# A change to a kernel

A Trainium2 kernel in raw Bass. Each change is traced through the code before it is run; then its result is given, and at the end why.

## The kernel

This version passes the check below. Parts that the changes do not touch are left out, as marked.

~~~python
from contextlib import ExitStack
import concourse.bass as bass
from concourse import mybir
F32 = mybir.dt.float32
BF16 = mybir.dt.bfloat16
F16 = mybir.dt.float16
U32 = mybir.dt.uint32
ALU = mybir.AluOpType
ACT = mybir.ActivationFunctionType
AX = mybir.AxisListType
P = 128
NEG = -1.0e30
# ... lines 13 to 15 left out
def build(nc, x, ctx_in, w, u, Wa, Wp, w_std, w_rec, Wi, bi, Wf, bf, ln_scale, gate_w, w_gate, w_up,
          w_down, out, NB=None, NE=None):
    B, T, D = x.shape
    H = w_std.shape[0]
    R = 8
    DH = D // H
    DS = DH - R
    KC = D // P
    E = gate_w.shape[1]
# ... lines 25 to 28 left out
    nb, ne = NB or B, NE or E
# ... lines 30 to 35 left out
    WSC = 256.0
# ... lines 37 to 39 left out
    with ExitStack() as whole:
        def sem(name):
            return whole.enter_context(nc.semaphore(name))
        def sbw(name, shape, dt=F32):
            return whole.enter_context(nc.sbuf_tensor(name, shape, dt))
        ps = whole.enter_context(nc.psum_tensor("ps", [P, 8, 512], F32))
        counts = sbw("counts", [P, E], U32)
        with ExitStack() as ctx:
            def sb(name, shape, dt=F32):
                return ctx.enter_context(nc.sbuf_tensor(name, shape, dt))
# ... lines 50 to 58 left out
            eps5 = sb("eps5", [P, 1])
            eps6 = sb("eps6", [P, 1])
# ... lines 61 to 70 left out
            zc = sb("zc", [P, KC, T])
# ... lines 72 to 88 left out
            ex = sb("ex", [P, KC, T])
            vT = sb("vT", [P, KC, T])
            gg = sb("gg", [P, KC, T])
            cc = sb("cc", [P, KC, T])
            gv = sb("gv", [P, KC, T])
# ... lines 94 to 103 left out
            qs = sb("qs", [P, KC, T])
            ks = sb("ks", [P, KC, T])
            vs = sb("vs", [P, D])
# ... lines 107 to 124 left out
            Lt = sb("Lt", [P, T])
            Rt = sb("Rt", [P, 4, T])
# ... lines 127 to 133 stand in the diff
            fe = sb("fe", [H, T])
# ... lines 135 to 138 left out
            fm = sb("fm", [H, T])
            efm = sb("efm", [H, T])
            dm = sb("dm", [P, 4, 4, T])
# ... lines 142 to 148 stand in the diff
            hrs = sb("hrs", [P, H])
            hn = sb("hn", [P, H, DH])
# ... lines 151 to 155 left out
            er = sb("er", [P, E])
            top = sb("top", [P, 8])
            er2 = sb("er2", [P, E])
            sel = sb("sel", [P, E])
            selb = sb("selb", [P, E], BF16)
# ... lines 161 to 167 stand in the diff
            kept = sb("kept", [P, E])
            key = sb("key", [P, E])
            key2 = sb("key2", [P, E])
            key3 = sb("key3", [P, E])
# ... lines 172 to 175 left out
            wpair = sb("wpair", [P, 8])
            junk = sb("junk", [P, 8, E])
            pos = sb("pos", [P, E])
            pair = sb("pair", [P, 8, 2], U32)
# ... lines 180 to 182 left out
            x1_ready = sem("x1_ready")
# ... lines 184 to 188 left out
            act_step = sem("act_step")
            dve_step = sem("dve_step")
# ... lines 191 to 206 left out
            e_ready = sem("e_ready")
# ... lines 208 to 218 left out
            q_ps = sem("q_ps")
# ... lines 220 to 226 stand in the diff
            nmT_ready = sem("nmT_ready")
            st_ps = sem("st_ps")
            p_ready = sem("p_ready")
# ... lines 230 to 234 left out
            kT2_free = sem("kT2_free")
            kT2_ready = sem("kT2_ready")
# ... lines 237 to 242 left out
            fm_ready = sem("fm_ready")
# ... lines 244 to 246 left out
            spread_ready = sem("spread_ready")
            l_ps = sem("l_ps")
            d_ready = sem("d_ready")
            qk_ps = sem("qk_ps")
            cm_ready = sem("cm_ready")
            vc_ps = sem("vc_ps")
            vc_ready = sem("vc_ready")
# ... lines 254 to 258 left out
            hvar_ready = sem("hvar_ready")
            hrs_ready = sem("hrs_ready")
            hn_ready = sem("hn_ready")
            x3_ready = sem("x3_ready")
            x3_go = sem("x3_go")
# ... lines 264 to 280 left out
            masks_ready = sem("masks_ready")
# ... lines 282 to 315 stand in the diff
            block = ctx.enter_context(nc.Block())
# ... lines 317 to 380 left out
            def _(pool):
# ... lines 382 to 456 left out
                pool.sem_inc(vT_free, 1)
# ... lines 458 to 468 stand in the diff
                    pool.wait_ge(ctx_used, 1)
                    pool.sem_inc(ctx_used, -1)
                    pool.tensor_tensor(cc[:, :, 1:T], cc[:, :, 1:T], sq_[:, :, 0:T - 1], ALU.add).then_inc(den_ready, 1)
                def hold_ctx():
                    pool.tensor_copy(vTk[:, :, :], vT[:, :, :]).then_inc(pool_step, 1)
# ... lines 474 to 483 left out
                def second_residual():
                    pool.wait_ge(hn_ready, 1)
                    pool.sem_inc(hn_ready, -1)
                    pool.tensor_tensor(hw[:, :], hn[:, :, :].rearrange("p h d -> p (h d)"), lnsc[:, :], ALU.mult).then_inc(pool_step, 1)
# ... lines 488 to 491 left out
                    pool.tensor_tensor(x3[:, :], x2[:, :], hw[:, :], ALU.add).then_inc(x3_ready, 1)
# ... lines 493 to 499 stand in the diff
                    pool.wait_ge(pool_step, 1)
                    pool.sem_inc(pool_step, -1)
                    pool.tensor_scalar(key3[:, :], key3[:, :], ROUND, None, ALU.add)
                    pool.tensor_tensor(kept[:, :], kept[:, :], sel[:, :], ALU.mult)
                    pool.tensor_tensor(key2[:, :], key2[:, :], slot1[:, :], ALU.add).then_inc(pool_step, 1)
                    pool.wait_ge(pool_step, 1)
                    pool.sem_inc(pool_step, -1)
                    pool.tensor_scalar(key3[:, :], key3[:, :], ROUND, 1.0 - P * COLS, ALU.subtract, ALU.mult).then_inc(pool_step, 1)
                    pool.wait_ge(pool_step, 1)
                    pool.sem_inc(pool_step, -1)
                    pool.tensor_tensor(key[:, :], key2[:, :], key3[:, :], ALU.add).then_inc(pool_step, 1)
                    pool.wait_ge(pool_step, 1)
                    pool.sem_inc(pool_step, -1)
                    pool.tensor_tensor(key2[:, :], key[:, :], kept[:, :], ALU.mult).then_inc(key_ready, 1)
                def make_pairs():
# ... lines 515 to 521 stand in the diff
                    pool.tensor_scalar(miss[:, :], miss[:, :], -1.0, None, ALU.add)
                    pool.tensor_scalar(tok_f[:, :], tok_f[:, :], float(T), None, ALU.add).then_inc(pool_step, 1)
                    pool.wait_ge(pool_step, 1)
                    pool.sem_inc(pool_step, -1)
                    pool.tensor_tensor(slotf[:, :], miss[:, :], keys[:, :], ALU.add).then_inc(pool_step, 1)
# ... lines 527 to 531 left out
                def store_pairs():
                    for k in range(8):
                        pool.indirect_dma_start(out=slot_d[:, :], out_offset=bass.IndirectOffsetOnAxis(ap=slots[:, k:k + 1], axis=0),
                                                in_=pair[:, k, :], in_offset=None).then_inc(pairs_stored, 16)
                pool.wait_ge(tabs_ready, 1)
                pool.sem_inc(tabs_ready, -1)
                pool.wait_ge(scratch_set, 80)
# ... lines 539 to 569 stand in the diff
                step(nb + 2, ahead=False, attn=False, mlstm=False)
                step(nb + 3, ahead=False, attn=False, mlstm=False, route=False)
                pairs_done(nb)
# ... lines 573 to 575 left out
            def _(act):
# ... lines 577 to 592 left out
                def rstd_of(n, eps):
# ... lines 594 to 599 left out
                def exp_k():
                    act.wait_ge(kT_ps, 1)
                    act.sem_inc(kT_ps, -1)
                    act.activation(ex[:, :, :].rearrange("p k t -> p (k t)"), ps[:, KT_BANK, :], ACT.Exp,
                                   bias=nshift[:, :]).then_inc(e_ready, 1)
                def vT_copy():
# ... lines 606 to 610 left out
                    act.activation(vT[:, :, :].rearrange("p k t -> p (k t)"), ps[:, CT_BANK, :], ACT.Copy).then_inc(vT_ready, 1)
                def xnT_copy():
                    act.wait_ge(xnT_ps, 1)
                    act.sem_inc(xnT_ps, -1)
                    act.activation(xnT[:, :, :].rearrange("p k t -> p (k t)"), ps[:, XN_BANK, :], ACT.Copy).then_inc(xnT_ready, 1)
# ... lines 616 to 630 stand in the diff
                    act.activation(nmT[:, :], ps[:, NM_BANK, 0:T], ACT.Copy).then_inc(nmT_ready, 1)
                def exps(r):
                    return act.activation(pT[:, r, :, :].rearrange("p c t -> p (c t)"), ps[:, S_BANK + r, :], ACT.Exp)
                def row_sum_inverse():
                    act.wait_ge(sum_ps, 1)
                    act.sem_inc(sum_ps, -1)
# ... lines 637 to 642 stand in the diff
                    act.sem_inc(qT_ps, -1)
                    act.activation(qT[:, :, :].rearrange("p k t -> p (k t)"), ps[:, QT_BANK, :], ACT.Copy).then_inc(qT_ready, 1)
                def log_gates():
                    act.wait_ge(g_ps, 1)
                    act.sem_inc(g_ps, -1)
                    act.activation(ig[:, :], ps[0:H, G_BANK, 0:T], ACT.Identity, bias=gbias[0:H, :])
                    act.activation(fg[:, :], ps[32:32 + H, G_BANK, 0:T], ACT.Identity, bias=gbias[32:32 + H, :]).then_inc(act_step, 1)
                    act.wait_ge(act_step, 1)
                    act.sem_inc(act_step, -1)
# ... lines 652 to 654 left out
                    act.activation(fe[:, :], fa[:, :], ACT.Exp, scale=-1.0).then_inc(act_step, 1)
                    act.wait_ge(act_step, 1)
                    act.sem_inc(act_step, -1)
                    act.activation(fl[:, :], fe[:, :], ACT.Ln, bias=1.0).then_inc(lf_parts, 1)
                def efm_part():
                    act.wait_ge(fm_ready, 1)
                    act.sem_inc(fm_ready, -1)
                    act.activation(efm[:, :], fm[:, :], ACT.Exp, scale=-1.0).then_inc(efm_ready, 1)
# ... lines 663 to 673 stand in the diff
                    act.wait_ge(vc_ps, 1)
                    act.sem_inc(vc_ps, -1)
                    act.activation(vc[:, :, 0:DH - 1], ps[:, VC_BANK, :].rearrange("p (h d) -> p h d", h=H)[:, :, 0:DH - 1],
                                   ACT.Copy).then_inc(vc_ready, 1)
                def hT_copy():
                    act.wait_ge(hT_ps, 1)
                    act.sem_inc(hT_ps, -1)
                    act.activation(hT[:, :, :].rearrange("p c t -> p (c t)"), ps[:, HT_BANK, :], ACT.Copy).then_inc(hT_ready, 1)
                def raw_heads():
                    return ps[:, HB_BANK:HB_BANK + 2, 0:8 * (DH + 1)].rearrange("p b (h e) -> p b h e", e=DH + 1)
# ... lines 684 to 690 stand in the diff
                       .then_inc(hsq_ready, 1)
# ... lines 692 to 698 stand in the diff
                def zT_copy(i):
                    act.wait_ge(zT_ps, 1)
                    act.sem_inc(zT_ps, -1)
                    act.activation(zT[:, :, :].rearrange("p k t -> p (k t)"), ps[:, ZT_BANK, :], ACT.Copy).then_inc(zT_ready, 1)
                    act.dma_start(z_d[bass.ds(i * P, P), :], zn[:, :]).then_inc(zn_stored, 16)
                def router_exp():
                    act.wait_ge(nmx_ready, 1)
                    act.sem_inc(nmx_ready, -1)
                    act.activation(er[:, :], ps[:, R_BANK, 0:E], ACT.Exp, bias=nmx[:, :]).then_inc(er_ready, 1)
                def x1_copy():
                    act.wait_ge(x1_go, 1)
# ... lines 710 to 771 stand in the diff
                step(0, attn=False, mlstm=False, route=False, pairs=False)
                step(1, mlstm=False, route=False, pairs=False)
                step(2, route=False, pairs=False)
                step(3, pairs=False)
                with act.Fori(4, nb) as j:
# ... lines 777 to 782 left out
            def _(pe):
# ... lines 784 to 789 left out
                def k_turn():
                    pe.wait_ge(kn_ready, 1)
                    pe.sem_inc(kn_ready, -1)
                    turn(KT_BANK, lambda c: kn[:, c * P:(c + 1) * P], kT_ps)
# ... lines 794 to 797 left out
                def y_turn():
                    pe.wait_ge(y_ready, 1)
                    pe.sem_inc(y_ready, -1)
                    turn(YT_BANK, lambda c: yy[:, c, :], yT_ps)
                def xn_turn():
                    pe.wait_ge(xn_ready, 1)
                    pe.sem_inc(xn_ready, -1)
                    turn(XN_BANK, lambda c: xn[:, c * P:(c + 1) * P], xnT_ps)
# ... lines 806 to 816 left out
                def v():
                    for k in range(KC):
                        m = pe.matmul(ps[:, V_BANK, :], xnT[:, k, :], wv[:, k, :], start=(k == 0), stop=(k == KC - 1))
                    m.then_inc(v_ps, 1)
# ... lines 821 to 837 left out
                def scores_turned():
                    masks(S_BANK, mask_st)
                    for c in range(4):
                        for r in range(4):
                            pe.matmul(ps[:, S_BANK + r, c * T:(c + 1) * T], ks[32 * r:32 * r + 32, c, :],
                                      qs[32 * r:32 * r + 32, c, :], start=False, stop=False, skip_group_check=True)
# ... lines 844 to 849 left out
                def row_sums():
                    for r in range(4):
                        m = pe.matmul(ps[32 * r:32 * r + 32, SUM_BANK, :], onesf[:, 0:DH],
                                      pT[:, r, :, :].rearrange("p c t -> p (c t)"), start=True, stop=True)
                    m.then_inc(sum_ps, 1)
                def weighted_v():
# ... lines 856 to 861 left out
                def project():
                    pe.wait_ge(oT_ready, 1)
                    pe.sem_inc(oT_ready, -1)
                    for k in range(KC):
                        m = pe.matmul(ps[:, PR_BANK, :], oT[:, k, :], wp[:, k, :], start=(k == 0), stop=(k == KC - 1))
                    m.then_inc(att_ps, 1)
# ... lines 868 to 881 left out
                def spread_gates():
                    pe.matmul(ps[:, LT_BANK, 0:T], sel_l[:, :], a17[:, :], start=True, stop=True).then_inc(lt_ps, 1)
# ... lines 884 to 896 left out
                def centre():
                    for c in range(4):
                        m = pe.matmul(ps[:, VC_BANK, c * P:(c + 1) * P], kT2[:, c, :], cmat[:, :], start=True, stop=True)
                    m.then_inc(vc_ps, 1)
                def head_sums():
                    for c in range(4):
                        for r in range(4):
                            m = pe.matmul(ps[32 * r:32 * r + 32, HT_BANK, c * T:(c + 1) * T], vc[:, 4 * c + r, :],
                                          cm[:, r, c, :], start=True, stop=True)
                    m.then_inc(hT_ps, 1)
                def max_back():
                    pe.wait_ge(efm_ready, 1)
                    pe.sem_inc(efm_ready, -1)
                    pe.transpose(ps[:, EN_BANK, EN_COL:EN_COL + H], efm[:, :], ident[0:H, 0:H])
# ... lines 911 to 918 left out
                def z_turn():
                    pe.wait_ge(zn_ready, 1)
                    pe.sem_inc(zn_ready, -1)
                    turn(ZT_BANK, lambda c: zn[:, c * P:(c + 1) * P], zT_ps)
                def router():
                    pe.wait_ge(zT_ready, 1)
                    pe.sem_inc(zT_ready, -1)
                    for k in range(KC):
                        m = pe.matmul(ps[:, R_BANK, 0:E], zT[:, k, :], gw[:, k, :], start=(k == 0), stop=(k == KC - 1))
                    m.then_inc(rl_ps, 1)
                def places():
                    pe.wait_ge(sel_ready, 1)
                    pe.sem_inc(sel_ready, -1)
                    pe.matmul(ps[:, R_BANK, 64:64 + E], ustrict[:, :], selb[:, :], start=True, stop=False)
# ... lines 933 to 960 stand in the diff
                        scores()
                    if mlstm:
# ... lines 963 to 1015 stand in the diff
                step(1, mlstm=False, route=False, pairs=False)
                step(2, route=False, pairs=False)
                step(3, pairs=False)
                with pe.Fori(4, nb) as j:
                    step(j)
# ... lines 1021 to 1028 left out
            def _(dve):
# ... lines 1030 to 1088 left out
                def past_weights():
                    dve.wait_ge(g_ready, 1)
                    dve.sem_inc(g_ready, -1)
                    dve.tensor_tensor_scan(flat(sq_), flat(dtab), flat(gg), 0.0, ALU.mult, ALU.add).then_inc(past_ready, 1)
# ... lines 1093 to 1101 stand in the diff
                def add_past_ctx():
                    dve.tensor_tensor(cv[:, :, 1:T], cv[:, :, 1:T], sp_[:, :, 0:T - 1], ALU.add).then_inc(dve_step, 1)
                    dve.wait_ge(dve_step, 1)
                    dve.sem_inc(dve_step, -1)
                def wkv_inverse():
                    dve.wait_ge(den_ready, 1)
                    dve.sem_inc(den_ready, -1)
                    dve.reciprocal(rden[:, :, :], cc[:, :, :]).then_inc(dve_step, 1)
                    dve.wait_ge(dve_step, 1)
                    dve.sem_inc(dve_step, -1)
                def wkv_ratio():
                    dve.tensor_tensor(yy[:, :, :], cv[:, :, :], rden[:, :, :], ALU.mult).then_inc(y_ready, 1)
                def first_residual():
                    dve.wait_ge(yT_ps, 1)
                    dve.sem_inc(yT_ps, -1)
# ... lines 1117 to 1123 stand in the diff
                def row_max():
                    dve.wait_ge(s_ps, 1)
                    dve.sem_inc(s_ps, -1)
                    dve.tensor_reduce(nm[:, :].rearrange("p (r j) -> p r j", r=4)[:, :, 0:4],
                                      ps[:, S_BANK:S_BANK + 4, :].rearrange("p r (c t) -> p r c t", c=4), AX.X, ALU.max,
                                      negate=True).then_inc(nm_ready, 1)
                def divide_by_row_sums():
                    dve.wait_ge(o_ps, 1)
                    dve.sem_inc(o_ps, -1)
# ... lines 1133 to 1139 stand in the diff
                    dve.wait_ge(dve_step, 1)
                    dve.sem_inc(dve_step, -1)
                def gate_sums():
# ... lines 1143 to 1153 left out
                    dve.tensor_tensor_scan(cmx[:, :], onesf[0:H, :], a17[0:H, :], -3.0e38, ALU.mult, ALU.max).then_inc(dve_step, 1)
                    dve.wait_ge(dve_step, 1)
                    dve.sem_inc(dve_step, -1)
                    dve.tensor_scalar(nx17[0:H, :], cmx[:, :], -1.0, None, ALU.mult).then_inc(m_ready, 1)
# ... lines 1158 to 1164 stand in the diff
                def wide(t, n):
                    return t[:, :].unsqueeze(2).to_broadcast([P, H, n])
                def normalizer():
                    dve.wait_ge(nabs_ready, 1)
                    dve.sem_inc(nabs_ready, -1)
# ... lines 1170 to 1176 stand in the diff
                    dve.wait_ge(hsq_ready, 1)
                    dve.sem_inc(hsq_ready, -1)
# ... lines 1179 to 1202 stand in the diff
                    dve.sem_inc(zn_stored, -16)
                    norm(3, x3[:, :], zn[:, :], zn_ready)
                def router_max():
                    dve.wait_ge(rl_ps, 1)
                    dve.sem_inc(rl_ps, -1)
                    dve.tensor_reduce(nmx[:, :], ps[:, R_BANK, 0:E], AX.X, ALU.max, negate=True).then_inc(nmx_ready, 1)
                def choose():
                    dve.wait_ge(er_ready, 1)
                    dve.sem_inc(er_ready, -1)
                    dve.max(top[:, :], er[:, :]).then_inc(dve_step, 1)
                    dve.wait_ge(dve_step, 1)
                    dve.sem_inc(dve_step, -1)
                    dve.match_replace(er2[:, :], top[:, :], er[:, :], -1.0).then_inc(dve_step, 1)
                    dve.wait_ge(dve_step, 1)
# ... lines 1217 to 1242 stand in the diff
                    dve.tensor_reduce(wpair[:, :], junk[:, :, :], AX.X, ALU.add).then_inc(keys_ready, 1)
                def step(j, ahead=True, attn=True, mlstm=True, route=True, pairs=True):
# ... lines 1245 to 1302 stand in the diff
                dve.wait_ge(scale_parts, 1)
# ... lines 1304 to 1369 left out
            def sb(name, shape, dt=F32):
                return ctx.enter_context(nc.sbuf_tensor(name, shape, dt))
# ... lines 1372 to 1781 left out
~~~

## The check

Each version is built for the chip and then run in the instruction-level simulator with its race detector on. The run must end, and the outputs must be finite and agree with the reference within bounds. A version can fail by a data race, a semaphore race, a deadlock, NaN or inf, wrong values, a read of memory that it has not written, or a refusal by the build. The simulator fills memory that was never written with NaN and refuses most reads of bytes that still belong to an earlier tile.

## Change 1, to the kernel above

~~~diff
--- before.py
+++ after.py
@@ -127,7 +127,6 @@
             hT = sb("hT", [P, 4, T])
             nabs = sb("nabs", [P, H])
             hvar2 = sb("hvar2", [P, H])
-            hsc = sb("hsc", [P, H])
             ig = sb("ig", [H, T])
             fg = sb("fg", [H, T])
             fa = sb("fa", [H, T])
@@ -142,7 +141,7 @@
             cm = sb("cm", [P, 4, 4, T])
             enT = sb("enT", [P, H])
             nrm = sb("nrm", [P, H])
-            rn = sb("rn", [P, H])
+            nrm2 = sb("nrm2", [P, H])
             hsq = sb("hsq", [P, H, DH])
             hvar = sb("hvar", [P, H])
             hlv = sb("hlv", [P, H])
@@ -161,7 +160,6 @@
             selacc = sb("selacc", [P, E], BF16)
             s8 = sb("s8", [P, 1])
             r8 = sb("r8", [P, 1])
-            wsel = sb("wsel", [P, E])
             slot1 = sb("slot1", [P, E])
             trash = sb("trash", [P, 1])
             tok_f = sb("tok_f", [P, 1])
@@ -220,7 +218,6 @@
             k_ps = sem("k_ps")
             v_ps = sem("v_ps")
             qk_ready = sem("qk_ready")
-            v_ready = sem("v_ready")
             s_ps = sem("s_ps")
             nm_ready = sem("nm_ready")
             nmT_ps = sem("nmT_ps")
@@ -282,34 +279,38 @@
             zeros_ready = sem("zeros_ready")
             tab_parts = sem("tab_parts")
             scale_parts = sem("scale_parts")
+            gv_ready = sem("gv_ready")
             vT_free = sem("vT_free")
-            places_taken = sem("places_taken")
-            yT_free = sem("yT_free")
-            ld_free = sem("ld_free")
-            KT_BANK = 2
-            CT_BANK = 1
-            YT_BANK = 1
-            XN_BANK = 0
-            Q_BANK = 2
+            cc_ready = sem("cc_ready")
+            qk0_taken = sem("qk0_taken")
+            qk3_taken = sem("qk3_taken")
+            d0_taken = sem("d0_taken")
+            sum_free = sem("sum_free")
+            en_taken = sem("en_taken")
+            KT_BANK = 0
+            CT_BANK = 7
+            YT_BANK = 3
+            XN_BANK = 3
+            Q_BANK = 5
             K_BANK = 0
-            V_BANK = 6
-            S_BANK = 0
-            NM_BANK = 6
-            SUM_BANK = 7
+            V_BANK = 1
+            S_BANK = 4
+            NM_BANK = 2
+            SUM_BANK = 2
             O_BANK = 4
-            PR_BANK = 5
-            QT_BANK = 7
-            G_BANK = 4
-            RT_BANK = 4
-            LT_BANK = 5
+            PR_BANK = 4
+            QT_BANK = 3
+            G_BANK = 0
+            RT_BANK = 3
+            LT_BANK = 0
             LD_BANK = 4
             QK_BANK = 0
-            VC_BANK = 5
+            VC_BANK = 1
             HT_BANK = 2
-            EN_BANK = 3
-            HB_BANK = 6
-            ZT_BANK = 6
-            R_BANK = 7
+            EN_BANK = 5
+            HB_BANK = 2
+            ZT_BANK = 1
+            R_BANK = 6
             EN_COL = 0
             blank = pT[:, :, :, :].rearrange("p a b t -> p (a b t)")[:, 0:2 * SLOTS // P].bitcast(U32)
             wraw = dm[:, :, :, :].rearrange("p a b t -> p (a b t)")
@@ -458,11 +459,11 @@
                 pool.sem_inc(kT2_free, 1)
                 pool.sem_inc(const_ready, 3)
                 def weigh_gg():
+                    pool.wait_ge(e_ready, 1)
+                    pool.sem_inc(e_ready, -1)
                     pool.tensor_tensor(gg[:, :, :], gam[:, :, :], ex[:, :, :], ALU.mult).then_inc(g_ready, 1)
                 def weigh_cc():
-                    pool.wait_ge(e_ready, 1)
-                    pool.sem_inc(e_ready, -1)
-                    pool.tensor_tensor(cc[:, :, :], zc[:, :, :], ex[:, :, :], ALU.mult)
+                    pool.tensor_tensor(cc[:, :, :], zc[:, :, :], ex[:, :, :], ALU.mult).then_inc(cc_ready, 1)
                 def add_past_weights():
                     pool.wait_ge(past_ready, 1)
                     pool.sem_inc(past_ready, -1)
@@ -493,7 +494,6 @@
                 def make_keys():
                     pool.wait_ge(pos_ready, 1)
                     pool.sem_inc(pos_ready, -1)
-                    pool.tensor_scalar(wsel[:, :], er[:, :], r8[:, :], 1.0 / WSC, ALU.mult, ALU.mult)
                     pool.tensor_scalar(kept[:, :], pos[:, :], float(CAP), None, ALU.is_lt)
                     pool.tensor_scalar(key3[:, :], pos[:, :], 0.5 - P / 2, 1.0 / P, ALU.add, ALU.mult)
                     pool.tensor_scalar(key2[:, :], pos[:, :], float(COLS), None, ALU.mult).then_inc(pool_step, 1)
@@ -515,7 +515,7 @@
                     pool.wait_ge(keys_ready, 1)
                     pool.sem_inc(keys_ready, -1)
                     pool.tensor_scalar(miss[:, :], keys[:, :], 0.0, trash[:, :], ALU.is_equal, ALU.mult)
-                    pool.tensor_copy(pair[:, :, 1].bitcast(F32), wpair[:, :])
+                    pool.tensor_scalar(pair[:, :, 1].bitcast(F32), wpair[:, :], r8[:, :], 1.0 / WSC, ALU.mult, ALU.mult)
                     pool.tensor_copy(pair[:, :, 0], tok_f[:, :].to_broadcast([P, 8])).then_inc(pool_step, 1)
                     pool.wait_ge(pool_step, 1)
                     pool.sem_inc(pool_step, -1)
@@ -539,31 +539,31 @@
                 pool.sem_inc(scratch_set, -80)
                 def pairs_done(n):
                     pool.wait_ge(pairs_stored, n * (16 * 8))
-                def step(j, ahead=True, attn=True, mlstm=True, route=True, pairs=True):
-                    if ahead:
+                def step(j, ahead=True, attn=True, mlstm=True, route=True, pairs=True, again=True):
+                    if ahead:
+                        weigh_gg()
                         weigh_cc()
-                        weigh_gg()
+                    if pairs:
+                        make_keys()
                     if route:
                         second_residual()
                     if ahead:
                         add_past_weights()
                     if pairs:
+                        if again:
+                            pairs_done(j - 4)
+                        make_pairs()
                         store_pairs()
                     if attn:
                         spread_ctx()
-                    if route:
-                        make_keys()
-                    if pairs:
-                        pairs_done(j - 3)
-                    if route:
-                        make_pairs()
                     if ahead:
                         hold_ctx()
                 step(0, attn=False, mlstm=False, route=False, pairs=False)
                 step(1, mlstm=False, route=False, pairs=False)
                 step(2, route=False, pairs=False)
                 step(3, pairs=False)
-                with pool.Fori(4, nb) as j:
+                step(4, again=False)
+                with pool.Fori(5, nb) as j:
                     step(j)
                 step(nb, ahead=False)
                 step(nb + 1, ahead=False, attn=False)
@@ -616,15 +616,15 @@
                 def q_copy():
                     act.wait_ge(q_ps, 1)
                     act.sem_inc(q_ps, -1)
-                    act.activation(qs[:, :, :].rearrange("p k t -> p (k t)"), ps[:, Q_BANK, :], ACT.Copy).then_inc(qk_ready, 1)
+                    act.activation(qs[:, :, :].rearrange("p k t -> p (k t)"), ps[:, Q_BANK, :], ACT.Copy)
                 def k_copy():
                     act.wait_ge(k_ps, 1)
                     act.sem_inc(k_ps, -1)
-                    act.activation(ks[:, :, :].rearrange("p k t -> p (k t)"), ps[:, K_BANK, :], ACT.Copy)
+                    act.activation(ks[:, :, :].rearrange("p k t -> p (k t)"), ps[:, K_BANK, :], ACT.Copy).then_inc(qk_ready, 1)
                 def v_copy():
                     act.wait_ge(v_ps, 1)
                     act.sem_inc(v_ps, -1)
-                    act.activation(vs[:, :], ps[:, V_BANK, :], ACT.Copy).then_inc(v_ready, 1)
+                    act.activation(vs[:, :], ps[:, V_BANK, :], ACT.Copy)
                 def nmT_copy():
                     act.wait_ge(nmT_ps, 1)
                     act.sem_inc(nmT_ps, -1)
@@ -637,6 +637,7 @@
                     act.activation(lsum[:, :], ps[:, SUM_BANK, :], ACT.Ln).then_inc(act_step, 1)
                     act.wait_ge(act_step, 1)
                     act.sem_inc(act_step, -1)
+                    act.sem_inc(sum_free, 1)
                     act.activation(rinv[:, :], lsum[:, :], ACT.Exp, scale=-1.0).then_inc(rinv_ready, 1)
                 def qT_copy():
                     act.wait_ge(qT_ps, 1)
@@ -663,11 +664,11 @@
                 def rt_copy():
                     act.wait_ge(rt_ps, 1)
                     act.sem_inc(rt_ps, -1)
-                    act.activation(Rt[:, :, :].rearrange("p c t -> p (c t)"), ps[:, RT_BANK, :], ACT.Copy)
+                    act.activation(Rt[:, :, :].rearrange("p c t -> p (c t)"), ps[:, RT_BANK, :], ACT.Copy).then_inc(spread_ready, 1)
                 def lt_copy():
                     act.wait_ge(lt_ps, 1)
                     act.sem_inc(lt_ps, -1)
-                    act.activation(Lt[:, :], ps[:, LT_BANK, 0:T], ACT.Copy).then_inc(spread_ready, 1)
+                    act.activation(Lt[:, :], ps[:, LT_BANK, 0:T], ACT.Copy)
                 def exp_log_d(r):
                     return act.activation(dm[:, r, :, :].rearrange("p c t -> p (c t)"), ps[:, LD_BANK + r, :], ACT.Exp)
                 def centred_copy():
@@ -684,7 +685,7 @@
                 def head_squares():
                     act.wait_ge(raw_ps, 1)
                     act.sem_inc(raw_ps, -1)
-                    act.activation(enT[:, :], ps[:, EN_BANK, EN_COL:EN_COL + H], ACT.Identity, bias=eps6[:, :])
+                    act.activation(enT[:, :], ps[:, EN_BANK, EN_COL:EN_COL + H], ACT.Identity, bias=eps6[:, :]).then_inc(en_taken, 1)
                     act.activation(nabs[:, :].rearrange("p (b h) -> p b h", b=2), raw_heads()[:, :, :, DH], ACT.Abs)\
                        .then_inc(nabs_ready, 1)
                     act.activation(hsq[:, :, :].rearrange("p (b h) d -> p b h d", b=2), raw_heads()[:, :, :, 0:DH], ACT.Square)\
@@ -692,7 +693,7 @@
                 def head_rstd():
                     act.wait_ge(hvar_ready, 1)
                     act.sem_inc(hvar_ready, -1)
-                    act.activation(hlv[:, :], hvar2[:, :], ACT.Ln, scale=1.0 / DH, bias=eps6[:, :]).then_inc(act_step, 1)
+                    act.activation(hlv[:, :], hvar2[:, :], ACT.Ln).then_inc(act_step, 1)
                     act.wait_ge(act_step, 1)
                     act.sem_inc(act_step, -1)
                     act.activation(hrs[:, :], hlv[:, :], ACT.Exp, scale=-0.5).then_inc(hrs_ready, 1)
@@ -710,62 +711,55 @@
                     act.sem_inc(x1_go, -1)
                     act.activation(x1[:, :], x1n[:, :], ACT.Copy).then_inc(x1_ready, 1)
                 def step(j, ahead=True, attn=True, mlstm=True, route=True, pairs=True):
-                    if route:
-                        hT_copy()
-                    if mlstm:
-                        centred_copy()
                     if ahead:
                         rstd_of(0, eps5)
                     if route:
-                        head_squares()
+                        act.wait_ge(l_ps, 1)
+                        act.sem_inc(l_ps, -1)
+                        exp_log_d(0).then_inc(d0_taken, 1)
+                        for r in (2, 3, 1):
+                            exp_log_d(r).then_inc(d_ready, 1)
                     if ahead:
                         exp_k()
                     if attn:
                         xnT_copy()
+                    if pairs:
+                        router_exp()
+                    if route:
+                        hT_copy()
+                        head_squares()
+                    if ahead:
+                        vT_copy()
                     if route:
                         head_rstd()
-                    if ahead:
-                        vT_copy()
+                    if mlstm:
+                        centred_copy()
+                        rstd_of(2, eps5)
+                    if attn:
+                        x1_copy()
+                        q_copy()
+                        k_copy()
+                        v_copy()
                     if route:
                         rstd_of(3, eps5)
                     if mlstm:
-                        rstd_of(2, eps5)
-                    if attn:
-                        k_copy()
-                        q_copy()
-                    if route:
-                        zT_copy(j - 3)
-                    if mlstm:
                         qT_copy()
+                        log_gates()
                     if attn:
                         nmT_copy()
-                    if mlstm:
-                        log_gates()
-                    if route:
-                        router_exp()
+                    if ahead:
+                        rstd_of(1, eps5)
+                    if route:
+                        zT_copy(j - 3)
                     if attn:
-                        x1_copy()
                         act.wait_ge(st_ps, 1)
                         act.sem_inc(st_ps, -1)
-                        for r in range(4):
-                            a = exps(r)
-                        a.then_inc(p_ready, 1)
-                        v_copy()
+                        for r in (3, 2, 1):
+                            exps(r)
+                        exps(0).then_inc(p_ready, 1)
                     if mlstm:
+                        lt_copy()
                         rt_copy()
-                        lt_copy()
-                        act.wait_ge(l_ps, 1)
-                        act.sem_inc(l_ps, -1)
-                        for r in range(3):
-                            exp_log_d(r).then_inc(d_ready, 1)
-                        exp_log_d(3).then_inc(act_step, 1)
-                        act.wait_ge(act_step, 1)
-                        act.sem_inc(act_step, -1)
-                        act.sem_inc(d_ready, 1)
-                        act.sem_inc(ld_free, 1)
-                    if ahead:
-                        rstd_of(1, eps5)
-                    if mlstm:
                         efm_part()
                     if attn:
                         row_sum_inverse()
@@ -933,28 +927,53 @@
                     pe.matmul(ps[:, R_BANK, 64:64 + E], onesb[:, :], selacc[:, :], start=False, stop=True).then_inc(pos_ps, 1)
                 def step(j, ahead=True, attn=True, mlstm=True, route=True, pairs=True):
                     if route:
-                        max_back()
+                        pe.wait_ge(d0_taken, 1)
+                        pe.sem_inc(d0_taken, -1)
+                    if mlstm:
+                        weighted_v()
+                    if route:
+                        pe.wait_ge(qk0_taken, 1)
+                        pe.sem_inc(qk0_taken, -1)
+                    if ahead:
+                        k_turn()
+                    if pairs:
+                        router()
+                    if route:
+                        pe.wait_ge(qk3_taken, 1)
+                        pe.sem_inc(qk3_taken, -1)
+                    if attn:
+                        xn_turn()
+                    if route:
+                        pe.wait_ge(cm_ready, 1)
+                        pe.sem_inc(cm_ready, -1)
+                        head_sums()
                     if ahead:
                         ctx_turn()
                     if mlstm:
-                        weighted_v()
-                    if route:
+                        pe.wait_ge(kT2_ready, 1)
+                        pe.sem_inc(kT2_ready, -1)
+                        centre()
+                    if route:
+                        max_back()
                         heads_back()
-                    if attn:
-                        xn_turn()
-                    if ahead:
-                        k_turn()
-                    if mlstm:
-                        pe.wait_ge(vc_ready, 1)
-                        pe.sem_inc(vc_ready, -1)
-                        project()
+                    if pairs:
+                        places()
                     if attn:
                         pe.wait_ge(xnT_ready, 1)
                         pe.sem_inc(xnT_ready, -1)
                         k()
+                    if mlstm:
+                        project()
+                    if route:
+                        pe.wait_ge(en_taken, 1)
+                        pe.sem_inc(en_taken, -1)
+                    if attn:
                         q()
-                    if route:
-                        z_turn()
+                    if mlstm:
+                        pe.wait_ge(vc_ready, 1)
+                        pe.sem_inc(vc_ready, -1)
+                    if attn:
+                        v()
                     if mlstm:
                         query_turn()
                     if attn:
@@ -963,53 +982,34 @@
                         pe.wait_ge(qT_ready, 1)
                         pe.sem_inc(qT_ready, -1)
                         gates()
-                    if route:
-                        router()
+                    if ahead:
+                        y_turn()
+                    if route:
+                        z_turn()
                     if attn:
                         max_turn()
+                        scores_turned()
                         pe.wait_ge(nmT_ready, 1)
                         pe.sem_inc(nmT_ready, -1)
-                        scores_turned()
                         minus_max()
-                        v()
                     if mlstm:
                         pe.wait_ge(m_ready, 1)
                         pe.sem_inc(m_ready, -1)
+                        spread_gates()
                         spread_sums()
-                    if route:
-                        places()
-                    if mlstm:
-                        spread_gates()
                     if attn:
                         pe.wait_ge(p_ready, 1)
                         pe.sem_inc(p_ready, -1)
-                    if ahead:
-                        y_turn()
-                    if route:
-                        pe.wait_ge(places_taken, 1)
-                        pe.sem_inc(places_taken, -1)
+                        row_sums()
                     if mlstm:
                         pe.wait_ge(spread_ready, 1)
                         pe.sem_inc(spread_ready, -1)
                         log_d()
-                    if ahead:
-                        pe.wait_ge(yT_free, 1)
-                        pe.sem_inc(yT_free, -1)
+                    if attn:
+                        pe.wait_ge(sum_free, 1)
+                        pe.sem_inc(sum_free, -1)
                     if mlstm:
                         qk()
-                        pe.wait_ge(ld_free, 1)
-                        pe.sem_inc(ld_free, -1)
-                    if attn:
-                        pe.wait_ge(v_ready, 1)
-                        pe.sem_inc(v_ready, -1)
-                        row_sums()
-                        pe.wait_ge(kT2_ready, 1)
-                        pe.sem_inc(kT2_ready, -1)
-                        centre()
-                    if mlstm:
-                        pe.wait_ge(cm_ready, 1)
-                        pe.sem_inc(cm_ready, -1)
-                        head_sums()
                 step(0, attn=False, mlstm=False, route=False, pairs=False)
                 pe.wait_ge(wts_scaled, 1)
                 pe.sem_inc(wts_scaled, -1)
@@ -1093,9 +1093,13 @@
                 def weighted_ctx():
                     dve.wait_ge(vT_ready, 1)
                     dve.sem_inc(vT_ready, -1)
-                    dve.tensor_tensor(gv[:, :, :], gg[:, :, :], vT[:, :, :], ALU.mult)
+                    dve.wait_ge(cc_ready, 1)
+                    dve.sem_inc(cc_ready, -1)
+                    dve.tensor_tensor(gv[:, :, :], gg[:, :, :], vT[:, :, :], ALU.mult).then_inc(gv_ready, 1)
                     dve.tensor_tensor(cv[:, :, :], cc[:, :, :], vT[:, :, :], ALU.mult).then_inc(ctx_used, 1)
                 def past_ctx():
+                    dve.wait_ge(gv_ready, 1)
+                    dve.sem_inc(gv_ready, -1)
                     dve.tensor_tensor_scan(flat(sp_), flat(dtab), flat(gv), 0.0, ALU.mult, ALU.add).then_inc(dve_step, 1)
                     dve.wait_ge(dve_step, 1)
                     dve.sem_inc(dve_step, -1)
@@ -1117,7 +1121,6 @@
                     dve.tensor_tensor(x1n[:, :], xt[:, :], ps[:, YT_BANK, :], ALU.add).then_inc(dve_step, 1)
                     dve.wait_ge(dve_step, 1)
                     dve.sem_inc(dve_step, -1)
-                    dve.sem_inc(yT_free, 1)
                     dve.sem_inc(x_free, 1)
                     dve.sem_inc(x1_go, 1)
                     stats(1, x1n[:, :])
@@ -1133,7 +1136,13 @@
                     dve.wait_ge(rinv_ready, 1)
                     dve.sem_inc(rinv_ready, -1)
                     dve.tensor_tensor(flat(oT), ps[:, O_BANK, :], rinv[:, :], ALU.mult).then_inc(oT_ready, 1)
+                def x2_free():
+                    dve.wait_ge(x3_ready, 1)
+                    dve.sem_inc(x3_ready, -1)
+                    dve.sem_inc(x3_go, 1)
                 def add_attention():
+                    dve.wait_ge(x1_ready, 1)
+                    dve.sem_inc(x1_ready, -1)
                     dve.wait_ge(att_ps, 1)
                     dve.sem_inc(att_ps, -1)
                     dve.tensor_tensor(x2[:, :], x1[:, :], ps[:, PR_BANK, :], ALU.add).then_inc(dve_step, 1)
@@ -1158,7 +1167,7 @@
                     dve.tensor_tensor(fm[:, :], cum[:, :], cmx[:, :], ALU.add).then_inc(dve_step, 1)
                     dve.wait_ge(dve_step, 1)
                     dve.sem_inc(dve_step, -1)
-                    dve.tensor_scalar(fm[:, :], fm[:, :], -86.0, None, ALU.max).then_inc(fm_ready, 1)
+                    dve.tensor_scalar(fm[:, :], fm[:, :], -50.0, None, ALU.max).then_inc(fm_ready, 1)
                 def decayed_scores(r):
                     return dve.scalar_tensor_tensor(cm[:, r, :, :].rearrange("p c t -> p (c t)"), ps[:, QK_BANK + r, :], QSCALE,
                                                     dm[:, r, :, :].rearrange("p c t -> p (c t)"), ALU.mult, ALU.mult)
@@ -1170,7 +1179,7 @@
                     dve.scalar_tensor_tensor(nrm[:, :], nabs[:, :], 1e-6, enT[:, :], ALU.add, ALU.max).then_inc(dve_step, 1)
                     dve.wait_ge(dve_step, 1)
                     dve.sem_inc(dve_step, -1)
-                    dve.reciprocal(rn[:, :], nrm[:, :]).then_inc(dve_step, 1)
+                    dve.scalar_tensor_tensor(nrm2[:, :], nrm[:, :], 1e-6, nrm[:, :], ALU.mult, ALU.mult).then_inc(dve_step, 1)
                     dve.wait_ge(dve_step, 1)
                     dve.sem_inc(dve_step, -1)
                 def head_var():
@@ -1179,24 +1188,15 @@
                     dve.tensor_reduce(hvar[:, :], hsq[:, :, :], AX.X, ALU.add).then_inc(dve_step, 1)
                     dve.wait_ge(dve_step, 1)
                     dve.sem_inc(dve_step, -1)
-                    dve.tensor_tensor(hvar[:, :], hvar[:, :], rn[:, :], ALU.mult).then_inc(dve_step, 1)
-                    dve.wait_ge(dve_step, 1)
-                    dve.sem_inc(dve_step, -1)
-                    dve.tensor_tensor(hvar2[:, :], hvar[:, :], rn[:, :], ALU.mult).then_inc(hvar_ready, 1)
+                    dve.scalar_tensor_tensor(hvar2[:, :], hvar[:, :], 1.0 / DH, nrm2[:, :], ALU.mult, ALU.add).then_inc(hvar_ready, 1)
                 def head_norm():
                     dve.wait_ge(hrs_ready, 1)
                     dve.sem_inc(hrs_ready, -1)
-                    dve.tensor_tensor(hsc[:, :], hrs[:, :], rn[:, :], ALU.mult).then_inc(dve_step, 1)
-                    dve.wait_ge(dve_step, 1)
-                    dve.sem_inc(dve_step, -1)
                     dve.tensor_tensor(hn[:, :, :].rearrange("p (b h) d -> p b h d", b=2),
                                       ps[:, HB_BANK:HB_BANK + 2, 0:8 * (DH + 1)].rearrange("p b (h e) -> p b h e", e=DH + 1)[:, :, :, 0:DH],
-                                      hsc[:, :].rearrange("p (b h) -> p b h", b=2).unsqueeze(3).to_broadcast([P, 2, 8, DH]),
+                                      hrs[:, :].rearrange("p (b h) -> p b h", b=2).unsqueeze(3).to_broadcast([P, 2, 8, DH]),
                                       ALU.mult).then_inc(hn_ready, 1)
                 def third_stats():
-                    dve.wait_ge(x3_ready, 1)
-                    dve.sem_inc(x3_ready, -1)
-                    dve.sem_inc(x3_go, 1)
                     stats(3, x3[:, :])
                 def third_norm():
                     dve.wait_ge(zn_stored, 16)
@@ -1217,26 +1217,24 @@
                     dve.sem_inc(dve_step, -1)
                     dve.tensor_scalar(sel[:, :], er2[:, :], 0.0, None, ALU.is_lt)
                     dve.tensor_scalar(selb[:, :], er2[:, :], 0.0, None, ALU.is_lt).then_inc(sel_ready, 1)
-                    dve.tensor_reduce(s8[:, :], top[:, :], AX.X, ALU.add).then_inc(dve_step, 1)
-                    dve.wait_ge(dve_step, 1)
-                    dve.sem_inc(dve_step, -1)
-                    dve.reciprocal(r8[:, :], s8[:, :])
                 def take_places():
                     dve.wait_ge(pos_ps, 1)
                     dve.sem_inc(pos_ps, -1)
                     dve.tensor_copy(pos[:, :], ps[:, R_BANK, 64:64 + E]).then_inc(pos_ready, 1)
-                    dve.tensor_tensor(selacc[:, :], selacc[:, :], selb[:, :], ALU.add).then_inc(places_taken, 1)
+                    dve.tensor_tensor(selacc[:, :], selacc[:, :], selb[:, :], ALU.add)
                 def best_keys():
                     dve.wait_ge(key_ready, 1)
                     dve.sem_inc(key_ready, -1)
+                    dve.tensor_reduce(s8[:, :], top[:, :], AX.X, ALU.add)
                     dve.max(keys[:, :], key2[:, :]).then_inc(dve_step, 1)
                     dve.wait_ge(dve_step, 1)
                     dve.sem_inc(dve_step, -1)
+                    dve.reciprocal(r8[:, :], s8[:, :])
                     dve.tensor_tensor(junk[:, :, :], key2[:, :].unsqueeze(1).to_broadcast([P, 8, E]),
                                       keys[:, :].unsqueeze(2).to_broadcast([P, 8, E]), ALU.is_equal).then_inc(dve_step, 1)
                     dve.wait_ge(dve_step, 1)
                     dve.sem_inc(dve_step, -1)
-                    dve.tensor_tensor(junk[:, :, :], junk[:, :, :], wsel[:, :].unsqueeze(1).to_broadcast([P, 8, E]),
+                    dve.tensor_tensor(junk[:, :, :], junk[:, :, :], er[:, :].unsqueeze(1).to_broadcast([P, 8, E]),
                                       ALU.mult).then_inc(dve_step, 1)
                     dve.wait_ge(dve_step, 1)
                     dve.sem_inc(dve_step, -1)
@@ -1245,58 +1243,63 @@
                     if ahead:
                         key_stats()
                         key_norm()
+                    if route:
+                        dve.wait_ge(qk_ps, 1)
+                        dve.sem_inc(qk_ps, -1)
+                        dve.sem_inc(kT2_free, 1)
+                        dve.wait_ge(d_ready, 1)
+                        dve.sem_inc(d_ready, -1)
+                        decayed_scores(0).then_inc(qk0_taken, 1)
+                        decayed_scores(2)
+                        dve.wait_ge(d_ready, 1)
+                        dve.sem_inc(d_ready, -1)
+                        decayed_scores(3).then_inc(qk3_taken, 1)
+                        dve.wait_ge(d_ready, 1)
+                        dve.sem_inc(d_ready, -1)
+                        decayed_scores(1).then_inc(cm_ready, 1)
                     if mlstm:
                         divide_by_row_sums()
+                    if pairs:
+                        router_max()
+                        choose()
+                    if ahead:
+                        past_weights()
+                    if pairs:
+                        take_places()
                     if route:
                         normalizer()
                         head_var()
+                    if ahead:
+                        weighted_ctx()
+                    if route:
                         head_norm()
-                    if ahead:
-                        past_weights()
-                        weighted_ctx()
-                    if route:
-                        third_stats()
+                    if pairs:
+                        best_keys()
+                    if ahead:
+                        past_ctx()
+                    if route:
+                        x2_free()
                     if mlstm:
                         add_attention()
                         stats(2, x2[:, :])
-                    if route:
-                        third_norm()
+                    if ahead:
+                        add_past_ctx()
+                    if route:
+                        third_stats()
                     if mlstm:
                         norm(2, x2[:, :], qn[:, :], qn_ready)
                     if ahead:
                         wkv_inverse()
+                    if route:
+                        third_norm()
+                    if ahead:
+                        wkv_ratio()
                     if attn:
                         row_max()
-                    if route:
-                        router_max()
-                    if ahead:
-                        past_ctx()
+                    if ahead:
+                        first_residual()
                     if mlstm:
                         gate_sums()
-                    if ahead:
-                        add_past_ctx()
-                    if route:
-                        choose()
-                    if ahead:
-                        wkv_ratio()
-                    if route:
-                        take_places()
-                    if attn:
-                        dve.wait_ge(x1_ready, 1)
-                        dve.sem_inc(x1_ready, -1)
-                    if ahead:
-                        first_residual()
-                    if mlstm:
-                        dve.wait_ge(qk_ps, 1)
-                        dve.sem_inc(qk_ps, -1)
-                        dve.sem_inc(kT2_free, 1)
-                        for r in range(4):
-                            dve.wait_ge(d_ready, 1)
-                            dve.sem_inc(d_ready, -1)
-                            a = decayed_scores(r)
-                        a.then_inc(cm_ready, 1)
-                    if route:
-                        best_keys()
                     if ahead:
                         norm(1, x1n[:, :], xn[:, :], xn_ready)
                 step(0, attn=False, mlstm=False, route=False, pairs=False)
~~~

### Trace

1. Hunks in order.
 - SBUF: `hsc`, `rn`, `wsel` removed, `nrm2` [P,H] added.
 - Semaphores: `v_ready`, `places_taken`, `yT_free`, `ld_free` out; `gv_ready`, `cc_ready`, `qk0_taken`, `qk3_taken`, `d0_taken`, `sum_free`, `en_taken` in.
 - Banks: KT, K, G, LT 0; V, VC, ZT 1; NM, SUM, HT 2; HB 2-3; YT, XN, QT, RT 3; O, PR 4; Q, EN 5; R 6; CT 7; QK 0-3; S and LD 4-7.
 - Pool: gg before cc, `make_keys` and `make_pairs` under `pairs`, r8 applied to `wpair`, `Fori(5, nb)`.
 - Activation: Ln without scale or bias, copies and incs reordered.
 - PE: new step order.
 - Vector: clamp -50, `nrm2` algebra, `x2_free`, x1_ready moved, new step order.

2. Do the step counts match? Route runs at steps 3..nb+2 (nb trips), pairs at 4..nb+3 (nb trips). At step 5 `pairs_done(1)` asks for 128, which step 4 stored. At nb+3 it asks for nb-1 batches, and the final call for nb. Pool now unrolls step 4 and its `Fori` starts at 5, so nb must be at least 6; B is not printed. The tails of Activation, PE and Vector are left out, so their step nb+3 is not seen.

3. PE start of step j (route): are banks 4-7 and 0-3 free? `exp_log_d(0)` gives d0_taken, then `weighted_v` writes bank 4. `decayed_scores(0)` needs the first d_ready, given by exp 2, so qk0_taken means that banks 0, 4 and 6 are read. `k_turn` (0) and `router` (6) follow. qk3_taken follows exp 3 and scores 2 and 3, freeing 2, 3 and 7 for `xn_turn`, `head_sums` and `ctx_turn`. cm_ready adds 1 and 5 for `centre` and `max_back`.

4. Bank 3: `heads_back` follows `xn_turn`. Its wait is left out, but its operand hT comes from `hT_copy`, after `xnT_copy` on a queue that the Trainium skill's PSUM page calls strict FIFO. `query_turn` needs qn_ready, after Vector's `head_norm`. `y_turn` follows the qT_ready wait. `spread_sums` follows m_ready, after `first_residual` read YT. `qk` follows spread_ready, now on `rt_copy`, which comes last.

5. Bank 1: `centre`, then vc_ready, then `v()`, then `z_turn`, whose own wait is zn_ready. Can `v_copy` still be reading? zn needs `rstd_of(3)`, and Activation issues that after `v_copy`. `qk` into bank 1 is behind spread_ready, after `zT_copy`. Closed also at nb+1, where `centred_copy` precedes `rstd_of(3)`.

6. Bank 0: `k()` waits xnT_ready, after `exp_k`. `gates` waits qT_ready, after `k_copy`. `spread_gates` waits m_ready, which depends on the gate values. Bank 2: NM follows `row_max`, after `head_norm`; `row_sums` follows nmT_ready; `qk` follows sum_free, which is raised after the Ln completes through act_step.

7. Banks 4-7 before `scores`: `project` was read by `add_attention` before qn_ready. Bank 5 needs en_taken before `q()`, then qk_ready. Bank 6 is read by `take_places`, earlier on Vector than qn. Bank 7 is read by `vT_copy`, before `k_copy`. `scores_turned` moves ahead of nmT_ready but stays behind `max_turn`, whose input comes from `row_max`. `log_d` follows p_ready; at nb+1, where attention is off, m_ready and en_taken cover banks 4-6.

8. x1 looks dangerous: `x1_copy` at step j copies batch j-1 while `add_attention` needs batch j-2. At step 2, x1_ready is 1 from step 1, and x1 holds batch 0. Activation puts `rstd_of(2)` before `x1_copy`, and its statistics come after `add_attention`. So the overwrite follows the read. x1n is rewritten by `first_residual` after `row_max`, whose s_ps needs `k_copy`, after `x1_copy`. Counts: nb increments, nb waits.

9. kT2: `centre` now runs in mlstm, at step j, before `qk` of that step. Vector raises kT2_free at the start of step j+1 after qk_ps. Pool's `spread_ctx(2)` then waits for Vector's step 3, which waits for PE's step 2. That needs only `spread_ctx(1)` and its initial credit. Activation's `vT_copy` in step 3 comes after its exponents, so no cycle closes.

10. Remaining cycles. Vector reaches `take_places` after `past_weights`; Pool's gg needs `exp_k`, which is early. PE issues `places` after `heads_back`; `hT_copy` follows `router_exp`, which Vector's `router_max` already served. Vector puts `weighted_ctx` before `head_norm`, and Activation puts `vT_copy` before `head_rstd`. `wkv_ratio` precedes `row_max`, as `y_turn` precedes `max_turn`. `rstd_of(1)` before `zT_copy` needs only `first_residual`. None closes.

11. ex, gg, cc, gv. gg raises g_ready and cc raises cc_ready; Vector waits for both. The next `exp_k` needs kn_ready, issued after the cc_ready wait, so ex is safe. `past_ctx` waits gv_ready for its read-after-write. cv is followed by the scan and its dve_step wait.

12. Router data. `best_keys` writes s8, then `max` with a wait, then r8, then junk with a wait; keys_ready comes later still. er is rewritten only after the next `router_max`, past `best_keys`. key2 is rewritten after `make_pairs` saw keys_ready. pair and slots are rewritten after pairs_done. selacc's add has no inc, but the next sel_ready is a later Vector instruction. A use of selacc after the last step would stand in left-out lines.

13. x2 and x3: `x2_free` waits x3_ready before `add_attention` overwrites x2, and `third_stats` follows it on the same engine. Statistics order is 0, 2, 3, 1 on both Vector and Activation.

14. Values. The old output is raw·rn·(var·rn²+1e-6)^-½; the new one is raw·(var+1e-6·nrm²)^-½, equal term by term. With the clamp, nrm reaches e^50 ≈ 5.2e21, and 1e-6·nrm·nrm ≈ 2.7e37 is below 3.4e38. With -86 it would overflow. The lower end is about 1e-18, whose Ln is finite. Clamped rows give near-zero heads either way. `wpair`·r8/WSC equals the former sum of er·r8/WSC, and r8 is a legal [P,1] operand.

15. Weighing. The riskiest access is `x1_copy` against `add_attention`, closed by `rstd_of(2, eps5)` standing before `x1_copy()`. Next is `z_turn` after `v()`, closed by `v_copy()` before `rstd_of(3, eps5)`. The residual risk lies in the unseen tails and in nb. No printed line leads to a failure, so the forecast is that the version passes.

Verdict before the run: it passes the check (chance of passing: 80 in 100).

### Result

The version passed the check. It also gave the right result on a Trainium2 chip.

## Why change 1 passed

A near version failed with a data race:

~~~text
RaceCondition: Single-core race (core 0)
READ(gv) without proper synchronization with prior op WRITE(gv) which is DVE instruction #22, but this READ is only synchronized with DVE instructions through #20.
Prior Instruction I-2971 : DVE TensorTensor out=[dt.float32@gv_set:[[512, 128], [1, 512]]] in=[dt.float32@gg_set:[[512, 128], [1, 512]], dt.float32@vT_set:[[512, 128], [1, 512]]] op=AluOpType.mult 
[cut]
~~~

From that version to this one:

~~~diff
--- before.py
+++ after.py
@@ -280,4 +280,5 @@
             tab_parts = sem("tab_parts")
             scale_parts = sem("scale_parts")
+            gv_ready = sem("gv_ready")
             vT_free = sem("vT_free")
             cc_ready = sem("cc_ready")
@@ -1095,7 +1096,9 @@
                     dve.wait_ge(cc_ready, 1)
                     dve.sem_inc(cc_ready, -1)
-                    dve.tensor_tensor(gv[:, :, :], gg[:, :, :], vT[:, :, :], ALU.mult)
+                    dve.tensor_tensor(gv[:, :, :], gg[:, :, :], vT[:, :, :], ALU.mult).then_inc(gv_ready, 1)
                     dve.tensor_tensor(cv[:, :, :], cc[:, :, :], vT[:, :, :], ALU.mult).then_inc(ctx_used, 1)
                 def past_ctx():
+                    dve.wait_ge(gv_ready, 1)
+                    dve.sem_inc(gv_ready, -1)
                     dve.tensor_tensor_scan(flat(sp_), flat(dtab), flat(gv), 0.0, ALU.mult, ALU.add).then_inc(dve_step, 1)
                     dve.wait_ge(dve_step, 1)
~~~

The most fragile new spot is `gv`. `weighted_ctx` writes it on the Vector engine, and in a step with only `ahead`, such as step 0, the next calls are the `cv` multiply and then `past_ctx`, whose scan reads `gv`. The new `.then_inc(gv_ready, 1)` on the `gv` multiply and `dve.wait_ge(gv_ready, 1)` before the scan order the pair.

The near version lacks exactly those lines. Its message names the DVE multiply that writes `gv` as instruction #22 and says the READ is synchronized only through #20. The cut message does not print the reader; it is likely the scan in `past_ctx`. The increment on the `cv` multiply goes to `ctx_used`, which Pool takes, so Vector never waited on it.

In the earlier kernel `gv` had no increment either. There `wkv_inverse` stood before `past_ctx`, and its `dve_step` wait, on a later Vector instruction, covered the write. The change moves `wkv_inverse` after `past_ctx`. In steps with `pairs`, `best_keys` still gives such a wait; earlier steps have none.

The rule is a skill page's and the message's: Vector queue order does not make a same-engine read-after-write safe. The page also measured that one intervening Vector op removed the stale read, and the `cv` multiply intervenes, so harm on the chip from the near version is unclear and not run.

The trace in hindsight. The forecast was right. Step 11 decided it: "`past_ctx` waits gv_ready for its read-after-write" is the pair that the near version's message names. It did not say that moving `wkv_inverse` made this wait necessary, and step 15 ranked `x1_copy` and `z_turn` as riskier.

Steps 2, 4, 7, 12 and 14 lean in part on left-out lines: the engine tails and `nb`, the waits in `heads_back` and `max_turn`, later use of `selacc`, and the value in `eps6`. The pass settles the tails, `nb` and the numeric range for the tested inputs.

To carry over. When Vector calls are reordered, list for each write without its own increment the later wait that used to cover its reader, and check that this wait still stands between them in every variant of the step, the first partial ones included.
